# A change to a kernel

A Trainium2 kernel in raw Bass. Each change is traced through the code before it is run; then its result is given, and at the end why.

## The inputs

From the reference program:

~~~python
kernel_name = 'mk_xattn_ffn_d4_seqx_r8_f9d2dc'
~~~

The reference program's inputs, by name, type and shape:

~~~text
x: float32 [16, 128, 256]
ctx_2048: float32 [16, 128, 256]
fside_S2_0: float32 [128]
mask_SxS2_bc0: bool [128, 128]
mask_BxS2_bk0: bool [16, 128]
L0_xattn_Wq: float32 [256, 256]
L0_xattn_bq: float32 [256]
L0_xattn_Wk: float32 [64, 256]
L0_xattn_bk: float32 [64]
L0_xattn_Wv: float32 [64, 256]
L0_xattn_bv: float32 [64]
L0_xattn_Wo: float32 [256, 256]
L0_xattn_bo: float32 [256]
L0_ffn_w_gate: float32 [1024, 256]
L0_ffn_w_up: float32 [1024, 256]
L0_ffn_w_down: float32 [256, 1024]
L1_xattn_k: float32 [16, 256]
L1_ffn_w_norm: float32 [256]
L1_ffn_w_router: float32 [256, 32]
L1_ffn_w_gate: float32 [32, 256, 176]
L1_ffn_w_up: float32 [32, 256, 176]
L1_ffn_w_down: float32 [32, 176, 256]
L1_ffn_sw_gate: float32 [256, 704]
L1_ffn_sw_up: float32 [256, 704]
L1_ffn_sw_down: float32 [704, 256]
L1_ffn_w_shared_gate: float32 [256, 1]
L2_xattn_Wq: float32 [256, 256]
L2_xattn_Wk: float32 [64, 256]
L2_xattn_Wv: float32 [64, 256]
L2_xattn_Wfc: float32 [256, 256]
L2_xattn_bfc: float32 [256]
L2_ffn_Wr: float32 [16, 256]
L2_ffn_bias: float32 [16]
L2_ffn_Wg: float32 [16, 256, 128]
L2_ffn_Wu: float32 [16, 256, 128]
L2_ffn_Wd: float32 [16, 128, 256]
L2_ffn_sWg: float32 [256, 128]
L2_ffn_sWu: float32 [256, 128]
L2_ffn_sWd: float32 [128, 256]
L3_ffn_gate_kernel: float32 [256, 8]
L3_ffn_wi_0: float32 [8, 256, 256]
L3_ffn_wi_1: float32 [8, 256, 256]
L3_ffn_wo: float32 [8, 256, 256]
~~~

## The kernel

This version passes the check below. Parts that the changes do not touch are left out, as marked.

~~~python
from contextlib import ExitStack, contextmanager
import numpy as np
import concourse.bass as bass
from concourse import mybir
P = 128
B = 16
T = B * P
D = 256
KC = D // P
H, HD = 32, 8
G = 8
R = H // G
# ... lines 13 to 53 left out
def after(t, n):
    return not isinstance(t, int) or t >= n
def ahead(t, n, total=B):
    return not isinstance(t, int) or t + n < total
EPS_Q = float(np.float32(1e-5))
FF = 1024
# ... lines 60 to 64 left out
class Core:
    def __init__(self, nc, ctx, dram):
# ... lines 67 to 85 left out
        self.identb = self.sb("identb", [P, P], BF16)
        self.head_of_row = self.sb("head_of_row", [P, R])
# ... lines 88 to 91 left out
        self.ctxT = self.sb("ctxT_all", [P, KC, B, P], F32, self.early)
# ... lines 93 to 129 left out
def load_inputs(core):
    nc, dram = core.nc, core.dram
    with core.stage() as st:
        const = core.sem("load_const", st)
        x_in = [core.sem(f"x_in{n}", st) for n in range(B // X_PART)]
        band = core.sb("load_band", [P, 4, R], F32, st)
# ... lines 136 to 143 left out
        def _(pool):
            pool.memset(core.minus_half[:, :], -0.5).then_inc(const, 1)
            pool.memset(core.ident[:, :], 0.0).then_inc(const, 1)
            pool.memset(core.identb[:, :], 0.0).then_inc(const, 1)
            pool.wait_ge(const, 3)
            for m in (core.ident, core.identb):
# ... lines 150 to 159 left out
        def _(dve):
# ... lines 161 to 164 left out
            dve.tensor_copy(core.same_block[:, :].rearrange("p (h i) -> p h i", i=HD),
                            band[:, :, :].rearrange("p g r -> p (g r)").unsqueeze(2).broadcast_to([P, P // HD, HD]))
# ... lines 167 to 174 left out
def load_ahead(core, sp):
    for n, key in enumerate(("l0f_wg", "l0f_wu", "l0f_wd")):
        sp.dma_start(core.ffn_raw[n][:, :], core.dram[key]).then_inc(core.ffn_in[n], 16)
    sp.dma_start(core.had[:, :], core.dram["had"]).then_inc(core.had_in, 16)
    for c in range(KC):
        sp.dma_start(core.ctxT[:, c, :, :], core.dram["ctxT"][:, :, c, :].rearrange("b p t -> p b t"))\
# ... lines 181 to 183 left out
def hold_experts(core, name, ctx):
    E, FE = EXPERTS[name]
    FCH = min(FE, P)
    core.experts[name] = (core.sb(f"{name}_w_gu_all", [P, E * KC * 2 * FE], F32, ctx),
                          core.sb(f"{name}_w_d_all", [FCH, E * (FE // FCH) * D], F32, ctx))
def load_experts(core, sp, name):
    w_gu_all, w_d_all = core.experts[name]
    E = EXPERTS[name][0]
# ... lines 192 to 194 left out
def gqa_attention(core, name, w, masked):
    nc, dram = core.nc, core.dram
    with core.stage() as st:
# ... lines 198 to 201 left out
        wq, wk, wo = (sb(n, [P, KC, D]) for n in ("wq", "wk", "wo"))
        wv = sb("wv", [P, KC, G * HD])
        bias_o = sb("bias_o", [P, D])
        if masked:
            bias_q, bias_k = sb("bias_q", [P, KC]), sb("bias_k", [P, KC])
            bias_v = sb("bias_v", [P, G * HD])
            pad_u8, pair_u8 = sb("pad_u8", [P, T], U8), sb("pair_u8", [P, P], U8)
            pad_neg, pair_neg = sb("pad_neg", [P, T], BF16), sb("pair_neg", [P, P], BF16)
            mask = [sb(f"mask{u}", [P, P], BF16) for u in range(2)]
        ctxT = [sb(f"ctxT{u}", [P, KC, P]) for u in range(2)]
        xn = sb("xn", [P, D])
        xnT = sb("xnT", [P, KC, P])
        qT, kT = [sb(f"qT{u}", [P, KC, P]) for u in range(2)], sb("kT", [P, KC, P])
        k_head = [sb(f"k_head{u}", [P, KC, R, P]) for u in range(2)]
        v_aug = [sb(f"v_aug{u}", [P, G, 32]) for u in range(2)]
        neg_max = sb("neg_max", [P, 4, R])
        prob = [sb(f"prob{s}", [P, W4]) for s in range(8)]
        probT = [sb(f"probT{s}", [P, W4]) for s in range(8)]
        o_sb = [sb(f"o_sb{c}", [P, W4]) for c in range(2)]
        recip = sb("recip", [P, R, 4])
        attn = [sb(f"attn{u}", [P, D]) for u in range(2)]
        attnT = sb("attnT", [P, KC, P])
        y_sb = sb("y_sb", [P, D])
        ps_s = [core.ps(f"{name}_ps_s{s}", [P, W4], F32, st) for s in range(4)]
# ... lines 226 to 236 stand in the diff
        rstd_done = sem("rstd_done")
        block = st.enter_context(nc.Block())
        @block.sync
        def _(sp):
            def load_ctx(b, u):
                sp.dma_start(ctxT[u][:, :, :], dram["ctxT"][bass.ds(b, 1)].rearrange("a p c t -> p (a c) t"))\
                  .then_inc(ctx_in[u], 16)
            load_ctx(0, 0)
            for buf, key in ((wq, "wq"), (wk, "wk"), (wv, "wv"), (wo, "wo")):
                sp.dma_start(buf[:, :, :], dram[w[key]]).then_inc(w_in, 16)
            sp.dma_start(bias_o[:, :], dram[w["bo"]].partition_broadcast(P)).then_inc(w_in, 16)
            if masked:
                sp.dma_start(bias_q[:, :], dram[w["bq"]]).then_inc(w_in, 16)
                sp.dma_start(bias_k[:, :], dram[w["bk"]]).then_inc(w_in, 16)
                sp.dma_start(bias_v[:, :], dram[w["bv"]].partition_broadcast(P)).then_inc(w_in, 16)
                sp.dma_start(pair_u8[:, :], dram["pair_mask"]).then_inc(w_in, 16)
                sp.dma_start(pad_u8[:, :], dram["pad_mask"].partition_broadcast(P)).then_inc(w_in, 16)
            load_ctx(1, 1)
            if masked:
                load_ahead(core, sp)
            with sp.Fori(0, (B - 2) // 2) as i:
                for u in range(2):
                    sp.wait_ge(v_put, i * 2 + u + 1)
                    load_ctx(i * 2 + u + 2, u)
            if not masked:
                load_experts(core, sp, "l2f")
        @block.gpsimd
        def _(pool):
            all_rstd(pool, core, rstd_done)
            for u in range(2):
                pool.memset(v_aug[u][:, :, :], 0.0).then_inc(const_done, 1)
            pool.wait_ge(const_done, 2)
            for u in range(2):
                pool.memset(v_aug[u][:, :, HD], 1.0).then_inc(const_done, 1)
            if masked:
                pool.wait_ge(w_in, 16 * n_loads)
                pool.tensor_scalar(pair_neg[:, :], pair_u8[:, :], NEG, 1.0, ALU.mult, ALU.mult)
                pool.tensor_scalar(pad_neg[:, :], pad_u8[:, :], NEG, 1.0, ALU.mult, ALU.mult)
                pool.drain()
            def spread(b, u):
                if after(b, 2):
                    pool.wait_ge(s_put, b * G - G)
# ... lines 279 to 285 stand in the diff
                                       core.head_of_row[:, :].unsqueeze(2).broadcast_to([P, R, P]), ALU.mult)\
                        .then_inc(k_spread, 1)
            over_tiles(pool, spread)
        @block.vector
        def _(dve):
            def xn_of(b):
                if after(b, 1):
                    dve.wait_ge(xnT_put, b)
# ... lines 294 to 299 stand in the diff
                if masked:
                    dve.tensor_tensor(v_aug[u][:, :, 0:HD], psv, bias_v[:, :].rearrange("p (g d) -> p g d", g=G),
                                      ALU.add).then_inc(v_done, 1)
                else:
                    dve.tensor_copy(v_aug[u][:, :, 0:HD], psv).then_inc(v_done, 1)
            def find_max(b, c, j):
                n = b * G + 4 * c + j
                dve.wait_ge(s_put, n + 1)
                dve.tensor_reduce(neg_max[:, j, :], ps_s[j][:, :].rearrange("p (r k) -> p r k", r=R),
                                  AX.X, ALU.max, negate=True).then_inc(max_done, 1)
            def copy_probT(b, c, j):
                n = b * G + 4 * c + j
                dve.wait_ge(t_put, n + 1)
                if after(b, 1) and j == 0:
                    dve.wait_ge(pv_put, b * 2 + c - 1)
                dve.tensor_copy(probT[4 * c + j][:, :], ps_t[j % 2][:, :]).then_inc(t_done, 1)
            def weigh(b, u, c):
                dve.wait_ge(r_put, b * 2 + c + 1)
                o = ps_o[:, :].rearrange("p (r g e) -> p r g e", r=R, g=4)
                dve.reciprocal(recip[:, :, :], o[:, :, :, HD])
                dve.drain()
                if c == 0 and after(b, 2):
                    dve.wait_ge(a_put, b - 1)
                dve.tensor_tensor(attn[u][:, c * P:c * P + P].rearrange("p (g r d) -> p r g d", g=4, r=R),
                                  o[:, :, :, 0:HD], recip[:, :, :].unsqueeze(3).broadcast_to([P, R, 4, HD]),
                                  ALU.mult).then_inc(attn_done, 1)
            def add_to_x(b):
                dve.wait_ge(y_put, b + 1)
                dve.tensor_tensor(y_sb[:, :], ps_io[:, D:2 * D], bias_o[:, :], ALU.add).then_inc(y_read, 1)
                dve.drain()
# ... lines 330 to 365 stand in the diff
        def _(act):
# ... lines 367 to 389 stand in the diff
                if after(b, 1):
                    act.wait_ge(t_put, n - 7)
                for r in range(R):
                    last = act.activation(prob[4 * c + j][:, r * P:r * P + P], ps_s[j][:, r * P:r * P + P], ACT.Exp,
                                          bias=neg_max[:, j, r:r + 1])
                last.then_inc(exp_done, 1)
            def copy_o(b, c):
                act.wait_ge(pv_put, b * 2 + c + 1)
# ... lines 398 to 431 stand in the diff
                pe.wait_ge(xn_done, b + 1)
# ... lines 433 to 466 stand in the diff
                        pe.wait_ge(exp_done, b * G + 4 * c + j - 3)
                    pe.matmul(ps_s[j][:, :], qT[u][rows, c, :], k_head[u][rows, c, :, :].rearrange("p r k -> p (r k)"),
                              start=not masked, stop=True).then_inc(s_put, 1)
            def turn_prob(b, c, j):
                n = b * G + 4 * c + j
                pe.wait_ge(exp_done, n + 1)
                if c or j >= 2 or after(b, 1):
                    pe.wait_ge(t_done, n - 1)
                for r in range(R):
                    last = pe.transpose(ps_t[j % 2][:, r * P:r * P + P], prob[4 * c + j][:, r * P:r * P + P],
                                        core.ident[:, :])
                last.then_inc(t_put, 1)
            def weigh_values(b, c, u):
                pe.wait_ge(t_done, b * G + 4 * c + 4)
                if c == 0:
                    pe.wait_ge(v_done, b + 1)
                if c or after(b, 1):
                    pe.wait_ge(attn_done, b * 2 + c)
                for j in range(4):
                    last = pe.matmul(ps_o[32 * j:32 * j + 32, :], v_aug[u][:, 4 * c + j, :], probT[4 * c + j][:, :],
                                     start=True, stop=True)
                last.then_inc(pv_put, 1)
            def turn_o(b, c):
                pe.wait_ge(o_done, b * 2 + c + 1)
                for r in range(R):
                    last = pe.transpose(ps_o[:, r * P:r * P + P], o_sb[c][:, r * P:r * P + P], core.ident[:, :])
# ... lines 493 to 502 stand in the diff
            def project_out(b):
                pe.wait_ge(a_done, b + 1)
                for c in range(KC):
# ... lines 506 to 545 stand in the diff
            project_out(B - 1)
def channel_attention(core, name):
    nc, dram = core.nc, core.dram
    CH, CD = 8, 16
    with core.stage() as st:
        def sb(n, shape, dt=F32):
            return core.sb(f"{name}_{n}", shape, dt, st)
        def sem(n):
            return core.sem(f"{name}_{n}", st)
        ctxT = [sb(f"ctxT{u}", [P, KC, P]) for u in range(2)]
        ctx = [sb(f"ctx{u}", [P, D]) for u in range(2)]
        xn = [sb(f"xn{u}", [P, D]) for u in range(2)]
        q_head = [sb(f"q_head{u}", [P, 2, D]) for u in range(2)]
        v_aug = [sb(f"v_aug{u}", [P, KC, CH, 32]) for u in range(2)]
# ... lines 560 to 565 left out
        ps_s = [core.ps(f"{name}_ps_s{s}", [P, W4], F32, st) for s in range(4)]
# ... lines 567 to 569 left out
        (const_done, xn_done, q_spread, v_done, s_put, max_done, exp_done, t_put, t_done_v, t_done_a, pv_put, o_done,
         r_put, attn_done, a_put, x_done) = (sem(n) for n in (
             "const_done", "xn_done", "q_spread", "v_done", "s_put", "max_done", "exp_done", "t_put",
             "t_done_v", "t_done_a", "pv_put", "o_done", "r_put", "attn_done", "a_put", "x_done"))
        ctx_in = [sem(f"ctx_in{u}") for u in range(2)]
        rstd_done = sem("rstd_done")
        block = st.enter_context(nc.Block())
        def ctx_loaded(eng, b, u):
            eng.wait_ge(ctx_in[u], (b - u) * 16 + 32)
        @block.sync
        def _(sp):
            def load_ctx(b, u):
                sp.dma_start(ctxT[u][:, :, :], dram["ctxT"][bass.ds(b, 1)].rearrange("a p c t -> p (a c) t"))\
                  .then_inc(ctx_in[u], 16)
                sp.dma_start(ctx[u][:, :], dram["ctx"][bass.ds(b, 1)].rearrange("a p d -> p (a d)"))\
                  .then_inc(ctx_in[u], 16)
            load_ctx(0, 0)
            load_ctx(1, 1)
            with sp.Fori(0, (B - 2) // 2) as i:
                for u in range(2):
                    sp.wait_ge(s_put, i * (2 * CH) + (u + 1) * CH)
                    sp.wait_ge(v_done, i * 2 + u + 1)
# ... lines 592 to 594 left out
        def _(pool):
            all_rstd(pool, core, rstd_done)
            for u in range(2):
                pool.memset(v_aug[u][:, :, :, :], 0.0).then_inc(const_done, 1)
            pool.wait_ge(const_done, 2)
            for u in range(2):
                pool.memset(v_aug[u][:, :, :, CD], 1.0).then_inc(const_done, 1)
            def spread(b, u):
                pool.wait_ge(xn_done, b + 1)
                if after(b, 2):
                    pool.wait_ge(s_put, b * CH - CH)
                pool.tensor_tensor(q_head[u][:, :, :], xn[u][:, :].unsqueeze(1).broadcast_to([P, 2, D]),
                                   core.odd_head_of_row[:, :].unsqueeze(2).broadcast_to([P, 2, D]), ALU.mult)\
# ... lines 608 to 610 left out
        def _(dve):
            def xn_of(b, u):
                if after(b, 2):
                    dve.wait_ge(q_spread, b - 1)
                normalise(dve, core, xn[u][:, :], b).then_inc(xn_done, 1)
            def find_max(b, c, j):
                dve.wait_ge(s_put, b * CH + 4 * c + j + 1)
                dve.tensor_reduce(neg_max[:, j, :], ps_s[j][:, :].rearrange("p (r k) -> p r k", r=2),
                                  AX.X, ALU.max, negate=True).then_inc(max_done, 1)
            def copy_probT(b, c, j):
                dve.wait_ge(t_put, b * CH + 4 * c + j + 1)
                if after(b, 1):
                    dve.wait_ge(pv_put, b * 2 + c - 1)
                dve.tensor_copy(probT[4 * c + j][:, :], ps_t[j % 2][:, :]).then_inc(t_done_v, 1)
            def weigh(b, u, c):
                dve.wait_ge(r_put, b * 2 + c + 1)
                o = ps_o[:, :].rearrange("p (m h e) -> p m h e", m=2, h=4)
                dve.reciprocal(recip[:, :, :], o[:, :, :, CD])
                dve.drain()
                if c == 0 and after(b, 2):
                    dve.wait_ge(a_put, b - 1)
                out = attn[u][:, :, :].rearrange("p m (h two d) -> p m h two d", two=2, d=CD)
                dve.tensor_tensor(out[:, :, :, c, :], o[:, :, :, 0:CD],
                                  recip[:, :, :].unsqueeze(3).broadcast_to([P, 2, 4, CD]), ALU.mult).then_inc(attn_done, 1)
            def add_to_x(b):
                dve.wait_ge(a_put, b + 1)
                dve.tensor_tensor(core.xt(b), core.xt(b), ps_out[:, :], ALU.add).then_inc(x_done, 1)
                dve.drain()
                row_stats(dve, core, b)
            def batch(b, u):
                for c in range(2):
                    if c == 0 and ahead(b, 1):
                        xn_of(b + 1, 1 - u)
                    find_max(b, c, 0)
                    find_max(b, c, 1)
                    before = (b, 0) if c else (b - 1, 1)
                    if c or after(b, 1):
                        copy_probT(*before, 1)
                    find_max(b, c, 2)
                    find_max(b, c, 3)
                    if c == 0 and after(b, 2):
                        add_to_x(b - 2)
                    if c or after(b, 1):
                        copy_probT(*before, 3)
                    if after(b, 1):
                        weigh(b - 1, 1 - u, c)
            dve.wait_ge(rstd_done, 1)
            xn_of(0, 0)
            over_tiles(dve, batch)
            copy_probT(B - 1, 1, 1)
            copy_probT(B - 1, 1, 3)
            weigh(B - 1, 1, 0)
            add_to_x(B - 2)
            weigh(B - 1, 1, 1)
            add_to_x(B - 1)
            finish_stats(dve, core)
        @block.scalar
        def _(act):
            def values(b, u):
                ctx_loaded(act, b, u)
                if after(b, 2):
                    act.wait_ge(pv_put, b * 2 - 2)
                act.activation(v_aug[u][:, :, :, 0:CD], ctxT[u][:, :, :].rearrange("p c (h d) -> p c h d", h=CH),
                               ACT.Copy).then_inc(v_done, 1)
            def exps(b, c, j):
                n = b * CH + 4 * c + j
                act.wait_ge(max_done, n + 1)
                if after(b, 1):
                    act.wait_ge(t_put, n - 7)
                for m in range(2):
                    last = act.activation(prob[4 * c + j][:, m * D:m * D + D], ps_s[j][:, m * D:m * D + D], ACT.Exp,
                                          bias=neg_max[:, j, m:m + 1])
                last.then_inc(exp_done, 1)
            def copy_probT(b, c, j):
                act.wait_ge(t_put, b * CH + 4 * c + j + 1)
                if after(b, 1):
                    act.wait_ge(pv_put, b * 2 + c - 1)
                act.activation(probT[4 * c + j][:, :], ps_t[j % 2][:, :], ACT.Copy).then_inc(t_done_a, 1)
            def copy_o(b, c):
                act.wait_ge(pv_put, b * 2 + c + 1)
                if after(b, 1):
                    act.wait_ge(r_put, b * 2 + c - 1)
                act.activation(o_sb[c][:, :], ps_o[:, :], ACT.Copy).then_inc(o_done, 1)
            def batch(b, u):
                for c in range(2):
                    before = (b, 0) if c else (b - 1, 1)
                    exps(b, c, 0)
                    if c or after(b, 1):
                        copy_probT(*before, 0)
                    exps(b, c, 1)
                    exps(b, c, 2)
                    if c or after(b, 1):
                        copy_probT(*before, 2)
                    exps(b, c, 3)
                    if after(b, 1):
                        copy_o(b - 1, c)
                    if c == 1 and ahead(b, 1):
                        values(b + 1, 1 - u)
            act.wait_ge(const_done, 4)
# ... lines 710 to 716 left out
        def _(pe):
            def scores(b, c, u):
                if c == 0:
                    ctx_loaded(pe, b, u)
                    pe.wait_ge(q_spread, b + 1)
                for m in range(2):
                    for j in range(4):
                        rows = slice(32 * j, 32 * j + 32)
                        if m == 0 and (c or after(b, 1)):
                            pe.wait_ge(exp_done, b * CH + 4 * c + j - 3)
                        mm = pe.matmul(ps_s[j][:, m * D:m * D + D], q_head[u][rows, c, m * P:m * P + P], ctx[u][rows, :],
                                       start=True, stop=True)
                        if m:
                            mm.then_inc(s_put, 1)
            def turn_prob(b, c, j):
                n = b * CH + 4 * c + j
                pe.wait_ge(exp_done, n + 1)
                if c or j >= 2 or after(b, 1):
                    pe.wait_ge((t_done_a, t_done_v)[j % 2], b * 4 + 2 * c + j // 2)
                for m in range(2):
                    for k in range(2):
                        last = pe.transpose(ps_t[j % 2][:, k * D + m * P:k * D + m * P + P],
                                            prob[4 * c + j][:, m * D + k * P:m * D + k * P + P], core.ident[:, :])
                last.then_inc(t_put, 1)
            def weigh_values(b, c, u):
                pe.wait_ge(t_done_a, b * 4 + 2 * c + 2)
                pe.wait_ge(t_done_v, b * 4 + 2 * c + 2)
                if c == 0:
                    pe.wait_ge(v_done, b + 1)
                if c or after(b, 1):
                    pe.wait_ge(attn_done, b * 2 + c)
                for k in range(2):
                    for j in range(4):
                        last = pe.matmul(ps_o[32 * j:32 * j + 32, :], v_aug[u][:, k, 2 * j + c, :],
                                         probT[4 * c + j][:, k * D:k * D + D], start=(k == 0), stop=(k == 1))
                last.then_inc(pv_put, 1)
            def turn_o(b, c):
                pe.wait_ge(o_done, b * 2 + c + 1)
                for m in range(2):
                    last = pe.transpose(ps_o[:, m * P:m * P + P], o_sb[c][:, m * P:m * P + P], core.ident[:, :])
                last.then_inc(r_put, 1)
            def turn_attn(b, u):
                pe.wait_ge(attn_done, b * 2 + 2)
                if after(b, 1):
                    pe.wait_ge(x_done, b)
                for m in range(2):
                    last = pe.transpose(ps_out[:, m * P:m * P + P], attn[u][:, m, :], core.ident[:, :])
                last.then_inc(a_put, 1)
            def batch(b, u):
                for c in range(2):
# ... lines 767 to 769 left out
                    before = (b, 0) if c else (b - 1, 1)
# ... lines 771 to 790 left out
def hadamard_ffn(core, name):
    nc, dram = core.nc, core.dram
    with core.stage() as st:
# ... lines 794 to 798 left out
        wq = [sb(f"w_int{n}", [P, KC * FF], BF16) for n in range(3)]
# ... lines 800 to 828 left out
        (const_done, sum_done, mean_put, scale_done, w_rounded, w_done, xq_done, deq_done, xqT_put, xqT_done, gate_put,
         up_put, silu_done, prod_done, mixed_done, mixT_put, mixT_done, had_put, b_scale, round_done, hq_done,
         hqT_put, hqT_done, y_put, x_done) = (sem(n) for n in (
# ... lines 832 to 837 left out
        def _(pool):
            all_rstd(pool, core, rstd_done)
            pool.memset(ones[:, :], 1.0).then_inc(const_done, 1)
            pool.memset(magic[:, :], MAGIC).then_inc(const_done, 1)
# ... lines 842 to 854 left out
        def _(dve):
# ... lines 856 to 864 left out
            def clip_weights():
                for n in range(3):
# ... lines 867 to 869 left out
                    dve.tensor_scalar(wq[n][:, :], raw[n][:, :], MAGIC, None, ALU.subtract).then_inc(w_done, 1)
# ... lines 871 to 909 left out
            def add_to_x(t, u):
                dve.wait_ge(y_put, t + 1)
                dve.scalar_tensor_tensor(out=core.xt(t), in0=ps_y, scalar=b_deq[u][:, :], in1=core.xt(t),
                                         op0=ALU.mult, op1=ALU.add).then_inc(x_done, 1)
                dve.drain()
                row_stats(dve, core, t)
# ... lines 916 to 936 left out
        def _(act):
            def copy_xqT(t, u):
# ... lines 939 to 941 left out
                act.activation(xqT[u][:, :, :].rearrange("p c t -> p (c t)"), ps_xqT, ACT.Copy).then_inc(xqT_done, 1)
# ... lines 943 to 948 left out
            def copy_mixedT(t, half):
# ... lines 950 to 952 left out
                act.activation(mixedT[:, half * W4:half * W4 + W4], ps_t[:, :], ACT.Copy).then_inc(mixT_done, 1)
# ... lines 954 to 959 left out
            def copy_hqT(t, half):
                act.wait_ge(hqT_put, 2 * t + half + 1)
                if after(t, 1) and half == 0:
                    act.wait_ge(y_put, t)
                act.activation(hqT[:, half * W4:half * W4 + W4], ps_hqT, ACT.Copy).then_inc(hqT_done, 1)
# ... lines 965 to 975 left out
            act.wait_ge(const_done, 2)
# ... lines 977 to 989 left out
        def _(pe):
# ... lines 991 to 1041 left out
            def down(t):
# ... lines 1043 to 1047 left out
                last.then_inc(y_put, 1)
# ... lines 1049 to 1061 left out
            pe.wait_ge(const_done, 2)
# ... lines 1063 to 1077 left out
def gated_long_conv(core, name):
# ... lines 1079 to 1081 left out
    with core.stage() as st:
# ... lines 1083 to 1086 left out
        ctxT, taps = core.ctxT, core.taps
# ... lines 1088 to 1093 left out
        ctx_in = [sem(f"ctx_in{r}") for r in range(RING)]
        rstd_done = sem("rstd_done")
        with ExitStack() as ph:
# ... lines 1097 to 1103 left out
            def _(sp):
                def load(b, r):
                    if after(b, RING):
                        sp.wait_ge(skipped, b - (RING - 1))
                    sp.dma_start(ctx[r][:, :], dram["ctx"][bass.ds(b, 1)].rearrange("a p d -> p (a d)"))\
                      .then_inc(ctx_in[r], 16)
# ... lines 1110 to 1114 left out
            def _(dve):
                dve.wait_ge(rstd_done, 1)
                dve.wait_ge(core.conv_in, 64)
                def gate(b, r):
                    u = r % 2
                    if after(b, 2):
                        dve.wait_ge(xnT_put, b - 1)
                    normalise(dve, core, xn[u][:, :], b).then_inc(xn_done, 1)
                    dve.drain()
                    dve.wait_ge(ctx_in[r], (b - r) * (16 // RING) + 16)
# ... lines 1125 to 1140 left out
            def _(act):
                def tile(b, u):
                    act.wait_ge(xnT_put, b + 1)
                    act.activation(vT[:, :, bass.ds(b, 1), :].rearrange("p c a t -> p c (a t)"),
                                   ps[u][:, 0:D].rearrange("p (c t) -> p c t", c=KC), ACT.Copy).then_inc(xnT_done, 1)
                over_tiles(act, tile)
            @block.tensor
            def _(pe):
                def tile(b, u):
                    pe.wait_ge(xn_done, b + 1)
                    if after(b, 2):
                        pe.wait_ge(xnT_done, b - 1)
                    for c in range(KC):
                        last = pe.transpose(ps[u][:, c * P:c * P + P], xn[u][:, c * P:c * P + P], core.ident[:, :])
                    last.then_inc(xnT_put, 1)
# ... lines 1156 to 1161 left out
        with ExitStack() as ph:
# ... lines 1163 to 1168 left out
            def _(pool):
                pool.wait_ge(core.conv_in, 64)
                def outer(h, u):
                    for c in range(KC):
                        i_rows = vT[:, c, :, bass.ds(h * N8, N8)].unsqueeze(2).broadcast_to([P, B, N8, N8])
                        j_rows = ctxT[:, c, :, bass.ds(h * N8, N8)].unsqueeze(3).broadcast_to([P, B, N8, N8])
                        if c == 0 and after(h, 2):
                            pool.wait_ge(y_put, h * 2 - 2)
# ... lines 1177 to 1180 left out
            def _(act):
                act.wait_ge(core.conv_in, 64)
                def stage(h, u):
                    if after(h, 2):
                        act.wait_ge(y_put, h * 2 - 2)
# ... lines 1186 to 1241 left out
def moe_ffn(core, name, E, K, FE, capacity=None, shared=0, rms=False, biased=False, renorm=False, top_softmax=False,
# ... lines 1243 to 1250 left out
    with core.stage() as st:
# ... lines 1252 to 1266 left out
        before, onesb = sb("before", [P, P], BF16), sb("onesb", [P, P], BF16)
# ... lines 1268 to 1296 left out
        if biased:
            bias = sb("bias", [P, E])
# ... lines 1299 to 1888 left out
STAGES = {
# ... lines 1890 to 1895 left out
    "L0A": lambda core: gqa_attention(core, "l0a", dict(
        wq="l0a_wq", wk="l0a_wk", wv="l0a_wv", wo="l0a_wo", bq="l0a_bq", bk="l0a_bk", bv="l0a_bv", bo="l0a_bo"), True),
    "L2A": lambda core: gqa_attention(core, "l2a", dict(
        wq="l2a_wq", wk="l2a_wk", wv="l2a_wv", wo="l2a_wo", bo="l2a_bo"), False),
# ... lines 1900 to 1903 left out
        core = Core(nc, ctx, dram)
        core.out = out
# ... lines 1906 to 1980 left out
~~~

## The check

Each version is built for the chip and then run in the instruction-level simulator with its race detector on. The run must end, and the outputs must be finite and agree with the reference within bounds. A version can fail by a data race, a semaphore race, a deadlock, NaN or inf, wrong values, a read of memory that it has not written, or a refusal by the build. The simulator fills memory that was never written with NaN and refuses most reads of bytes that still belong to an earlier tile.

## Change 1, to the kernel above

~~~diff
--- before.py
+++ after.py
@@ -226,11 +226,11 @@
         ps_t = [core.ps(f"{name}_ps_t{s}", [P, W4], F32, st) for s in range(2)]
         ps_o = core.ps(f"{name}_ps_o", [P, W4], F32, st)
         ps_io = core.ps(f"{name}_ps_io", [P, W4], F32, st)
-        (w_in, const_done, mask_done, xn_done, xnT_put, xnT_done, qk_put, qk_done,
+        (w_in, const_done, mask_done, xn_done, xnT_put, xnT_done, q_put, q_done, k_put, k_done,
          k_spread, v_put, v_done, s_put, max_done, exp_done, t_put, t_done, pv_put, o_done, r_put, attn_done,
          a_put, a_done, y_put, y_read) = (sem(n) for n in (
-             "w_in", "const_done", "mask_done", "xn_done", "xnT_put", "xnT_done", "qk_put",
-             "qk_done", "k_spread", "v_put", "v_done", "s_put", "max_done", "exp_done", "t_put", "t_done",
+             "w_in", "const_done", "mask_done", "xn_done", "xnT_put", "xnT_done", "q_put", "q_done",
+             "k_put", "k_done", "k_spread", "v_put", "v_done", "s_put", "max_done", "exp_done", "t_put", "t_done",
              "pv_put", "o_done", "r_put", "attn_done", "a_put", "a_done", "y_put", "y_read"))
         ctx_in = [sem(f"ctx_in{u}") for u in range(2)]
         n_loads = 10 if masked else 5
@@ -279,7 +279,7 @@
                 if masked:
                     pool.tensor_tensor(mask[u][:, :], pair_neg[:, :], pad_neg[:, bass.ds(b * P, P)], ALU.add)\
                         .then_inc(mask_done, 1)
-                pool.wait_ge(qk_done, b * 4 + 4)
+                pool.wait_ge(k_done, b * 2 + 2)
                 for c in range(KC):
                     pool.tensor_tensor(k_head[u][:, c, :, :],
                                        kT[:, c:c + 1, :].broadcast_to([P, R, P]),
@@ -294,6 +294,7 @@
                 normalise(dve, core, xn[:, :], b).then_inc(xn_done, 1)
             def values(b, u):
                 dve.wait_ge(v_put, b + 1)
+                dve.wait_ge(q_done, b * 2 + 2)
                 psv = ps_io[:, 0:G * HD].rearrange("p (g d) -> p g d", g=G)
                 if after(b, 2):
                     dve.wait_ge(pv_put, b * 2 - 2)
@@ -330,36 +331,48 @@
                 dve.tensor_tensor(core.xt(b), core.xt(b), y_sb[:, :], ALU.add)
                 dve.drain()
                 row_stats(dve, core, b)
+            def copy_attnT(b):
+                dve.wait_ge(a_put, b + 1)
+                if after(b, 1):
+                    dve.wait_ge(y_put, b)
+                dve.tensor_copy(attnT[:, :, :].rearrange("p c t -> p (c t)"), ps_io[:, 0:D]).then_inc(a_done, 1)
             def batch(b, u):
-                for c in range(2):
-                    if c == 0 and ahead(b, 1):
-                        xn_of(b + 1)
-                    for j in range(4):
-                        find_max(b, c, j)
-                    before = (b, 0) if c else (b - 1, 1)
-                    if c or after(b, 1):
-                        copy_probT(*before, 0)
-                        copy_probT(*before, 1)
-                    if c == 0 and after(b, 2):
-                        add_to_x(b - 2)
-                    if c or after(b, 1):
-                        copy_probT(*before, 2)
-                        copy_probT(*before, 3)
-                    if c == 1 and ahead(b, 1):
-                        values(b + 1, 1 - u)
-                    if after(b, 1):
-                        weigh(b - 1, 1 - u, c)
+                if after(b, 2):
+                    weigh(b - 2, u, 1)
+                values(b, u)
+                if ahead(b, 1):
+                    xn_of(b + 1)
+                for j in range(4):
+                    find_max(b, 0, j)
+                if after(b, 1):
+                    copy_probT(b - 1, 1, 0)
+                    copy_probT(b - 1, 1, 1)
+                if after(b, 2):
+                    copy_attnT(b - 2)
+                if after(b, 1):
+                    copy_probT(b - 1, 1, 2)
+                    copy_probT(b - 1, 1, 3)
+                if after(b, 2):
+                    add_to_x(b - 2)
+                if after(b, 1):
+                    weigh(b - 1, 1 - u, 0)
+                for j in range(4):
+                    find_max(b, 1, j)
+                for j in range(4):
+                    copy_probT(b, 0, j)
             dve.wait_ge(rstd_done, 1)
             xn_of(0)
             dve.wait_ge(w_in, 16 * n_loads)
             dve.wait_ge(const_done, 4)
-            values(0, 0)
             over_tiles(dve, batch)
+            weigh(B - 2, 0, 1)
             for j in range(4):
                 copy_probT(B - 1, 1, j)
+            copy_attnT(B - 2)
+            add_to_x(B - 2)
             weigh(B - 1, 1, 0)
-            add_to_x(B - 2)
             weigh(B - 1, 1, 1)
+            copy_attnT(B - 1)
             add_to_x(B - 1)
             finish_stats(dve, core)
         @block.scalar
@@ -367,23 +380,29 @@
             def copy_xnT(b):
                 act.wait_ge(xnT_put, b + 1)
                 if after(b, 1):
-                    act.wait_ge(qk_put, b)
+                    act.wait_ge(q_put, b)
                 act.activation(xnT[:, :, :].rearrange("p c t -> p (c t)"), ps_io[:, 0:D], ACT.Copy)\
                     .then_inc(xnT_done, 1)
-            def copy_qk(b, u):
-                act.wait_ge(qk_put, b + 1)
+            def copy_k(b):
+                act.wait_ge(k_put, b + 1)
                 if after(b, 1):
                     act.wait_ge(k_spread, b * 2)
+                for c in range(KC):
+                    if masked:
+                        act.activation(kT[:, c, :], ps_io[:, c * P:c * P + P], ACT.Identity, bias=bias_k[:, c:c + 1])\
+                            .then_inc(k_done, 1)
+                    else:
+                        act.activation(kT[:, c, :], ps_io[:, c * P:c * P + P], ACT.Copy).then_inc(k_done, 1)
+            def copy_q(b, u):
+                act.wait_ge(q_put, b + 1)
                 if after(b, 2):
                     act.wait_ge(s_put, b * G - G)
-                for n, (to, bias) in enumerate(((kT, "k"), (qT[u], "q"))):
-                    for c in range(KC):
-                        src = ps_io[:, (KC - KC * n + c) * P:(KC - KC * n + c + 1) * P]
-                        if masked:
-                            act.activation(to[:, c, :], src, ACT.Identity,
-                                           bias=(bias_q if bias == "q" else bias_k)[:, c:c + 1]).then_inc(qk_done, 1)
-                        else:
-                            act.activation(to[:, c, :], src, ACT.Copy).then_inc(qk_done, 1)
+                for c in range(KC):
+                    src = ps_io[:, D + c * P:D + c * P + P]
+                    if masked:
+                        act.activation(qT[u][:, c, :], src, ACT.Identity, bias=bias_q[:, c:c + 1]).then_inc(q_done, 1)
+                    else:
+                        act.activation(qT[u][:, c, :], src, ACT.Copy).then_inc(q_done, 1)
             def exps(b, c, j):
                 n = b * G + 4 * c + j
                 act.wait_ge(max_done, n + 1)
@@ -398,34 +417,32 @@
                 if after(b, 1):
                     act.wait_ge(r_put, b * 2 + c - 1)
                 act.activation(o_sb[c][:, :], ps_o[:, :], ACT.Copy).then_inc(o_done, 1)
-            def copy_attnT(b):
-                act.wait_ge(a_put, b + 1)
+            def batch(b, u):
+                exps(b, 0, 0)
+                exps(b, 0, 1)
+                if ahead(b, 1):
+                    copy_k(b + 1)
+                exps(b, 0, 2)
+                exps(b, 0, 3)
                 if after(b, 1):
-                    act.wait_ge(y_put, b)
-                act.activation(attnT[:, :, :].rearrange("p c t -> p (c t)"), ps_io[:, 0:D], ACT.Copy)\
-                    .then_inc(a_done, 1)
-            def batch(b, u):
-                for c in range(2):
-                    exps(b, c, 0)
-                    exps(b, c, 1)
-                    if c == 1 and ahead(b, 1):
-                        copy_qk(b + 1, 1 - u)
-                    if c == 0 and after(b, 2):
-                        copy_attnT(b - 2)
-                    exps(b, c, 2)
-                    exps(b, c, 3)
-                    if after(b, 1):
-                        copy_o(b - 1, c)
-                    if c == 0 and ahead(b, 1):
-                        copy_xnT(b + 1)
+                    copy_o(b - 1, 0)
+                exps(b, 1, 0)
+                exps(b, 1, 1)
+                if ahead(b, 1):
+                    copy_xnT(b + 1)
+                exps(b, 1, 2)
+                exps(b, 1, 3)
+                if ahead(b, 1):
+                    copy_q(b + 1, 1 - u)
+                if after(b, 1):
+                    copy_o(b - 1, 1)
             copy_xnT(0)
             act.wait_ge(w_in, 16 * n_loads)
-            copy_qk(0, 0)
+            copy_k(0)
+            copy_q(0, 0)
             over_tiles(act, batch)
             copy_o(B - 1, 0)
-            copy_attnT(B - 2)
             copy_o(B - 1, 1)
-            copy_attnT(B - 1)
         @block.tensor
         def _(pe):
             def turn_xn(b):
@@ -433,34 +450,45 @@
                 if after(b, 3):
                     pe.wait_ge(y_read, b - 2)
                 elif b:
-                    pe.wait_ge(v_done, b)
+                    pe.wait_ge(k_done, b * 2 + 2)
                 for c in range(KC):
                     last = pe.transpose(ps_io[:, c * P:c * P + P], xn[:, c * P:c * P + P], core.ident[:, :])
                 last.then_inc(xnT_put, 1)
-            def project_qk(b, u):
+            def project_q(b):
+                for m in range(KC):
+                    for c in range(KC):
+                        last = pe.matmul(ps_io[:, D + m * P:D + m * P + P], wq[:, c, m * P:m * P + P], xnT[:, c, :],
+                                         start=(c == 0), stop=(c == KC - 1))
+                last.then_inc(q_put, 1)
+            def project_k(b, u):
+                pe.wait_ge(ctx_in[u], (b - u) * 8 + 16)
+                if after(b, 1):
+                    pe.wait_ge(v_done, b)
+                else:
+                    pe.wait_ge(xnT_done, 1)
+                for m in range(KC):
+                    for c in range(KC):
+                        last = pe.matmul(ps_io[:, m * P:m * P + P], wk[:, c, m * P:m * P + P], ctxT[u][:, c, :],
+                                         start=(c == 0), stop=(c == KC - 1))
+                last.then_inc(k_put, 1)
+            def project_v(b, u):
                 pe.wait_ge(xnT_done, b + 1)
-                pe.wait_ge(ctx_in[u], (b - u) * 8 + 16)
-                for n, (wt, src) in enumerate(((wq, xnT), (wk, ctxT[u]))):
-                    for m in range(KC):
-                        for c in range(KC):
-                            last = pe.matmul(ps_io[:, (n * KC + m) * P:(n * KC + m + 1) * P],
-                                             wt[:, c, m * P:m * P + P], src[:, c, :], start=(c == 0), stop=(c == KC - 1))
-                last.then_inc(qk_put, 1)
-            def project_v(b, u):
-                pe.wait_ge(qk_done, b * 4 + 4)
                 for c in range(KC):
                     last = pe.matmul(ps_io[:, 0:G * HD], ctxT[u][:, c, :], wv[:, c, :], start=(c == 0), stop=(c == KC - 1))
                 last.then_inc(v_put, 1)
+            def masks(b, c, u):
+                if not masked:
+                    return
+                if c == 0:
+                    pe.wait_ge(mask_done, b + 1)
+                for j in range(4):
+                    if c or after(b, 1):
+                        pe.wait_ge(exp_done, b * G + 4 * c + j - 3)
+                    pe.matmul(ps_s[j][:, :].rearrange("p (r k) -> p r k", r=R), core.identb[:, :],
+                              mask[u][:, :].unsqueeze(1).broadcast_to([P, R, P]), start=True, stop=False)
             def scores(b, c, u):
-                if masked:
-                    if c == 0:
-                        pe.wait_ge(mask_done, b + 1)
-                    for j in range(4):
-                        if c or after(b, 1):
-                            pe.wait_ge(exp_done, b * G + 4 * c + j - 3)
-                        pe.matmul(ps_s[j][:, :].rearrange("p (r k) -> p r k", r=R), core.identb[:, :],
-                                  mask[u][:, :].unsqueeze(1).broadcast_to([P, R, P]), start=True, stop=False)
                 pe.wait_ge(k_spread, b * 2 + c + 1)
+                pe.wait_ge(q_done, b * 2 + c + 1)
                 for j in range(4):
                     rows = slice(32 * j, 32 * j + 32)
                     if not masked and (c or after(b, 1)):
@@ -493,10 +521,12 @@
                 last.then_inc(r_put, 1)
             def turn_attn(b, u):
                 pe.wait_ge(attn_done, b * 2 + 2)
-                if not ahead(b, 2):
+                if ahead(b, 3):
+                    pe.wait_ge(k_done, b * 2 + 8)
+                elif b == B - 3:
+                    pe.wait_ge(v_done, B)
+                else:
                     pe.wait_ge(y_read, b)
-                else:
-                    pe.wait_ge(v_done, b + 3)
                 for c in range(KC):
                     last = pe.transpose(ps_io[:, c * P:c * P + P], attn[u][:, c * P:c * P + P], core.ident[:, :])
                 last.then_inc(a_put, 1)
@@ -506,40 +536,52 @@
                     last = pe.matmul(ps_io[:, D:2 * D], attnT[:, c, :], wo[:, c, :], start=(c == 0), stop=(c == KC - 1))
                 last.then_inc(y_put, 1)
             def batch(b, u):
-                for c in range(2):
-                    scores(b, c, u)
-                    if c == 0 and after(b, 2):
-                        turn_attn(b - 2, u)
-                    if c == 1 and ahead(b, 1):
-                        project_qk(b + 1, 1 - u)
-                    before = (b, 0) if c else (b - 1, 1)
-                    if c or after(b, 1):
-                        turn_prob(*before, 0)
-                        turn_prob(*before, 1)
-                    if after(b, 1):
-                        weigh_values(b - 1, c, 1 - u)
-                    if c == 0 and after(b, 2):
-                        project_out(b - 2)
-                    if c == 1 and ahead(b, 1):
-                        project_v(b + 1, 1 - u)
-                    if c or after(b, 1):
-                        turn_prob(*before, 2)
-                        turn_prob(*before, 3)
-                    if c == 0 and ahead(b, 1):
-                        turn_xn(b + 1)
-                    if after(b, 1):
-                        turn_o(b - 1, c)
+                masks(b, 0, u)
+                if after(b, 2):
+                    turn_o(b - 2, 1)
+                scores(b, 0, u)
+                if ahead(b, 1):
+                    project_k(b + 1, 1 - u)
+                if after(b, 1):
+                    turn_prob(b - 1, 1, 0)
+                    turn_prob(b - 1, 1, 1)
+                    weigh_values(b - 1, 0, 1 - u)
+                if after(b, 2):
+                    turn_attn(b - 2, u)
+                if after(b, 1):
+                    turn_prob(b - 1, 1, 2)
+                    turn_prob(b - 1, 1, 3)
+                if after(b, 2):
+                    project_out(b - 2)
+                masks(b, 1, u)
+                if after(b, 1):
+                    turn_o(b - 1, 0)
+                scores(b, 1, u)
+                if ahead(b, 1):
+                    turn_xn(b + 1)
+                turn_prob(b, 0, 0)
+                turn_prob(b, 0, 1)
+                if after(b, 1):
+                    weigh_values(b - 1, 1, 1 - u)
+                if ahead(b, 1):
+                    project_v(b + 1, 1 - u)
+                    project_q(b + 1)
+                turn_prob(b, 0, 2)
+                turn_prob(b, 0, 3)
             turn_xn(0)
             pe.wait_ge(w_in, 16 * n_loads)
-            project_qk(0, 0)
+            project_k(0, 0)
+            pe.wait_ge(k_done, 2)
             project_v(0, 0)
+            project_q(0)
             over_tiles(pe, batch)
+            turn_o(B - 2, 1)
             for j in range(4):
                 turn_prob(B - 1, 1, j)
             weigh_values(B - 1, 0, 1)
-            turn_o(B - 1, 0)
             turn_attn(B - 2, 0)
             project_out(B - 2)
+            turn_o(B - 1, 0)
             weigh_values(B - 1, 1, 1)
             turn_o(B - 1, 1)
             turn_attn(B - 1, 1)
~~~

### Trace

1. Hunks, in order.
- Names: `qk_put, qk_done` become `q_put, q_done, k_put, k_done`, which is two more semaphores.
- Pool: `spread` waits `k_done, b * 2 + 2`.
- DVE: `values` also waits `q_done, b * 2 + 2`. `copy_attnT` moves here from ACT. `batch` is reordered, with `weigh(.,1)` one batch later and `values(b)` at the start of batch b. The tail is reordered.
- ACT: `copy_qk` splits into `copy_k` (ps_io columns 0:256) and `copy_q` (256:512). The batch is reordered.
- PE: `turn_xn` and `turn_attn` get new waits. The projections split into q, k and v. `masks` splits from `scores`. Batch, prologue and tail are reordered.

2. ps_io is [P, W4] fp32 at 512 columns, one bank. The PSUM page of the Trainium skill says two engines may not touch one bank and quadrant at once, even at disjoint columns. Every hand-over on ps_io must therefore be ordered. PE's order in batch b is project_k(b+1), turn_attn(b-2), project_out(b-2), turn_xn(b+1), project_v(b+1), project_q(b+1).

3. Into project_k(b+1): it waits `v_done` >= b+1, so values(b) has finished. Is copy_q(b) finished too? values waits `q_done` >= 2b+2, both q copies, so DVE carries that order. ACT and DVE also cannot read together there. project_q(b) may still be writing when `v_put` fires, and the same q_done wait holds DVE back, since copy_q needs `q_put`. For tile 0 the else arm waits `xnT_done, 1`, and the tail of the prologue waits `k_done, 2` before project_v(0) overwrites columns 0:256.

4. Into turn_attn(t), t = b-2: `k_done` >= 2t+8 = 2(b+1)+2, which is copy_k(b+1).
- t=0 (b=2): 8, the copies of tiles 0 to 3.
- t=12 (b=14): 32, tile 15.
- t=13: ahead(13,3) is 16<16, false; `b == B - 3` waits v_done 16, which is values(15), hence copy_q(15) too. No project_k(16) exists.
- t=14, 15: y_read 14 and 15, add_to_x(13) and add_to_x(14).

A loop-variable t takes the first arm, valid up to t=12. b=15 has to be an int already, because `ahead(b, 1)` would otherwise be true for it; over_tiles itself is left out.

5. project_out waits `a_done`, so DVE's copy_attnT has left the bank. turn_xn(n) for n>=3 waits y_read >= n-2: at n=b+1 that is b-1, the count add_to_x(b-2) gives. For n=1, 2 it waits k_done 4 and 6, which are copy_k(1) and copy_k(2), the last users then. project_v waits xnT_done n+1. The bank is handed over in order at each step.

6. ps_o: PE runs turn_o(b-2,1), weigh_values(b-1,0), turn_o(b-1,0), weigh_values(b-1,1). weigh_values(b-1,0) waits attn_done 2b-2, weigh(b-2,1); weigh_values(b-1,1) waits 2b-1, weigh(b-1,0). turn_o waits o_done, copy_o waits pv_put, weigh waits r_put. Each count matches the new order because c still alternates.

7. SBUF reuse.
- kT: copy_k(n) waits k_spread 2n, both spreads of n-1.
- qT[u]: s_put 8n-8, scores through n-2.
- xnT: q_put n; project_v does not read xnT, so project_q is its last reader.
- attnT: DVE waits y_put b, project_out(b-1).
- v_aug[u]: pv_put 2b-2, weigh_values(b-2,1), issued in PE batch b-1.
- ctxT[u]: its reload waits v_put, and project_k precedes project_v on PE, where matmuls complete in order.
- attn[u]: `a_put, b - 1` still covers turn_attn(b-2) of the same half.
- scores(b,c) waits q_done 2b+c+1, the half it reads.

8. prob and probT: PE turns (b-1,1,0..3), then (b,0,0..3), and DVE copies in the same sequence, so n indexes t_put and t_done correctly. copy_probT(b,0,0) needs pv_put 2b-1, weigh_values(b-1,0); copy_probT(b-1,1,0) needs 2b-2, weigh_values(b-2,1). exps(b,1,j) waits t_put 8b+j-3, turn_prob(b-1,1,j).

9. Does hoisting `masks` break accumulation? masks(b,1) opens ps_s[j] after exp_done 8b+j+1, exps(b,0,j). Between it and scores only turn_o runs, in ps_o's bank, so the has_written bits of ps_s stay set. mask[u] is rewritten only after s_put 8b-8. Unmasked, the exp wait stays inside scores. find_max's neg_max write follows s_put, hence exp_done of the earlier reader.

10. Deadlock, middle batch b.
- PE masks(b,0) and turn_o(b-2,1) need ACT batch b-1 only.
- DVE weigh and values(b) follow, then project_k(b+1) runs.
- find_max(b,0), then exps(b,0,0..1), then copy_k(b+1) (pool spread(b) is independent), then turn_attn.
- PE turn_prob(b-1,1,0..1) precede turn_attn, and DVE copies them before copy_attnT. turn_prob 2 and 3 need copies 0 and 1 only.
- copy_attnT, project_out, the remaining copies, and add_to_x.
- masks(b,1) needs exps(b,0,3); turn_o(b-1,0) needs copy_o(b-1,0), just after it on ACT and dependent on the earlier weigh_values(b-1,0).
- weigh(b-1,0), scores(b,1), find_max(b,1), turn_xn(b+1), exps(b,1,0..1), copy_xnT.
- weigh_values(b-1,1) needs attn_done 2b-1, available. Then project_v, project_q, copy_q, copy_o(b-1,1).
- turn_prob(b,0,2) needs t_done 8b+1, copy_probT(b,0,0), which follows find_max(b,1,3) on DVE and needs no later PE work.

No cycle appears.

11. First trip: values(0) in DVE batch 0 needs v_put 1 and q_done 2, both from prologues, and project_k(1) then gets v_done 1. ctx_in[1] needs 16; tile 2 needs (2-0)*8+16=32, two loads.

12. Tail. PE: turn_o(14,1), from copy_o(14,1) ending ACT batch 15; turns of (15,1); weigh_values(15,0) with attn_done 30; turn_attn(14); project_out(14); turn_o(15,0); weigh_values(15,1) with attn_done 31; turn_o(15,1); turn_attn(15) with y_read 15. DVE follows in kind: weigh(14,1), the copies, copy_attnT(14), add_to_x(14), weigh(15,0), weigh(15,1), copy_attnT(15), add_to_x(15). The two adjacent weighs share recip, but the second waits r_put 32, which lies behind attn_done 31. ACT's copy_o(15,0) and copy_o(15,1) match.

13. Semaphores and legality: each new one is raised by a single engine and waited with monotone counts. DVE `tensor_copy` of fp32 from PSUM to SBUF is legal, and ACT's bias slices keep their form. Two extra stage semaphores are small; the total is not printed.

14. No fault found. The riskiest new access is values reading ps_io while q is written and copied in the same bank; `dve.wait_ge(q_done, b * 2 + 2)` closes it. The next is turn_attn after copy_k, closed by `pe.wait_ge(k_done, b * 2 + 8)`. The forecast is a pass, with the left-out over_tiles as the remaining uncertainty.

Verdict before the run: it passes the check (chance of passing: 91 in 100).

### Result

The version passed the check. It also gave the right result on a Trainium2 chip.

## Why change 1 passed

A near version failed with a data race:

~~~text
PsumBankConflict: PSUM bank conflict (core 0): Activation READ(l0a_ps_io) and the earlier PE WRITE(l0a_ps_io) both use PSUM bank 7, partitions 0-31, and nothing orders them: the earlier instruction is PE instruction #12 and engine Activation is only synchronized with PE instructions through #10.
Prior Instruction I-1289 :  PE Matmult out=[dt.float32@l0a_ps_io_set:[[512, 128], [1, 64]]] in=[dt.float32@l0a_wv_set+64:[[128, 128], [1, 64]], dt.float32@l0a_ctxT0_set+128:[[256, 128], [1, 128]]] start_tensor_calc=False stop_tensor_calc=True tile_size=(128, 128) tile_position=(0, 0)  update:S[l0a_v_put]++1
[cut]
~~~

From that version to this one:

~~~diff
--- before.py
+++ after.py
@@ -456,5 +456,4 @@
                 last.then_inc(xnT_put, 1)
             def project_q(b):
-                pe.wait_ge(xnT_done, b + 1)
                 for m in range(KC):
                     for c in range(KC):
@@ -474,4 +473,5 @@
                 last.then_inc(k_put, 1)
             def project_v(b, u):
+                pe.wait_ge(xnT_done, b + 1)
                 for c in range(KC):
                     last = pe.matmul(ps_io[:, 0:G * HD], ctxT[u][:, c, :], wv[:, c, :], start=(c == 0), stop=(c == KC - 1))
@@ -565,6 +565,6 @@
                     weigh_values(b - 1, 1, 1 - u)
                 if ahead(b, 1):
+                    project_v(b + 1, 1 - u)
                     project_q(b + 1)
-                    project_v(b + 1, 1 - u)
                 turn_prob(b, 0, 2)
                 turn_prob(b, 0, 3)
@@ -573,6 +573,6 @@
             project_k(0, 0)
             pe.wait_ge(k_done, 2)
+            project_v(0, 0)
             project_q(0)
-            project_v(0, 0)
             over_tiles(pe, batch)
             turn_o(B - 2, 1)
~~~

All of this meets in one bank. `ps_io` holds k, v and xn in columns 0:256 and q in 256:512, so the PSUM page forbids two engines in it at once on the same partitions, even in disjoint columns.

The easiest place to break is the pair `project_v(b + 1, 1 - u)` then `project_q(b + 1)`. For PE's writes to this bank ACT's `copy_q` waits only `q_put`; its `s_put` wait guards `qT[u]`. Here that increment sits on the last q matmul, behind every v matmul, and the TensorE page has matmuls complete in program order. So PE has left the bank when ACT reads it. DVE's `values` then waits `q_done, b * 2 + 2`, so it reads only after both q copies.

The near version issued `project_q` first. `q_put` then covered PE only through #10, while the `l0a_wv` matmul, #12, still wrote `l0a_ps_io`; the message names that write against an Activation READ. The reader is likely `copy_q`, the ACT read that `q_put` releases. The two swaps in the near diff, in `batch` and in the prologue, cure this.

`pe.wait_ge(xnT_done, b + 1)` moves with the order: it now stands before `project_v`, after tile 0 the first to overwrite columns `copy_xnT` reads (for tile 0 `project_k` is first, behind its own `xnT_done, 1` wait).

The trace in hindsight. The forecast was right. Steps 2, 3 and 5 carry it: PE order, the `q_done` wait and the `xnT_done` wait. The trace never says why `copy_q` cannot meet `project_v`, the pair that is likely in the near version's message; step 14 ranks `values` as riskiest instead.

Step 10 is loose twice. "need ACT batch b-1 only" is false when masked: `masks(b, 0)` also waits `mask_done, b + 1`, from Pool. "need copies 0 and 1 only" omits `exp_done, n + 1`, which is 8b-1 and 8b for those two turns. Neither makes a cycle. Step 3 is also wrong that project_v(0) overwrites columns 0:256: it writes `ps_io[:, 0:G * HD]`, which is 0:64. The wait on `k_done, 2` is needed all the same, because the bank is shared.

Step 4 rested on left-out `over_tiles` for the integer tail; the pass settles that doubt.

To carry over. When a projection is split into separately signalled matmul groups that share one PSUM bank, check that the semaphore releasing each reader is raised after every PE write to that bank that is not held until the reader is done, not merely after the reader's own columns.
